# A change to a kernel

A Trainium2 kernel in raw Bass for eight cores. Each change is traced through the code before it is run; then its result is given, and at the end why.

## The inputs

From the reference program:

~~~python
kernel_name = 'mk_macaron_d1_jaxref_2048_2e7bca'
~~~

The reference program's inputs, by name, type and shape, before any split over the cores:

~~~text
L0_attn_u: float32 [4, 4096, 2048]
L0_attn_A_factors: float32 [8, 2, 2]
L0_attn_W_b_rank: float32 [2048, 64]
L0_attn_W_b_state: float32 [64, 256]
L0_attn_W_c_rank: float32 [256, 64]
L0_attn_W_c_model: float32 [64, 2048]
L0_attn_D_vec: float32 [2048]
L0_ffn_SU_ug: float32 [2048]
L0_ffn_SU_dp: float32 [8192]
L0_ffn_Wscale_ug: float32 [16384]
L0_ffn_Wscale_dp: float32 [2048]
L0_ffn_W_up: float32 [8192, 2048]
L0_ffn_W_gate: float32 [8192, 2048]
L0_ffn_W_down: float32 [2048, 8192]
~~~

## The kernel

This version passes the check below. Parts that the changes do not touch are left out, as marked.

~~~python
import contextlib
import numpy as np
import concourse.bass as bass
import concourse.mybir as mybir
from concourse.bass_utils import run_bass_kernel_spmd
F32 = mybir.dt.float32
BF16 = mybir.dt.bfloat16
AF = mybir.ActivationFunctionType
OP = mybir.AluOpType
D = 2048
TOK = 2048
NS = 4
SC = 512
NKT = 16
II = 8192
NIT = 64
PB = 256
# ... lines 18 to 24 stand in the diff
_NC_CACHE = {}
def _had(n):
    h = np.array([[1.0]], dtype=np.float32)
    while h.shape[0] < n:
        h = np.block([[h, h], [h, -h]])
    return np.ascontiguousarray(h.astype(np.float32))
class Prog:
# ... lines 32 to 36 left out
    def tok(self, sem):
        return (sem, self.cnt.get(id(sem), 0))
    def _waits(self, eng, toks):
        ws = []
        for t in toks:
            if t is None:
# ... lines 43 to 47 left out
            assert val <= self.cnt.get(id(sem), 0)
            key = (eng, id(sem))
            if val > self.seen.get(key, 0):
                self.seen[key] = val
                ws.append((sem, val))
        return ws
    def st(self, eng, fn, waits=(), inc=True):
        ws = self._waits(eng, waits)
        if not inc:
            self.steps[eng].append((fn, ws, None))
            return None
        sem = self.sem[eng]
        self.cnt[id(sem)] = self.cnt.get(id(sem), 0) + 1
        self.steps[eng].append((fn, ws, (sem, 1)))
        return self.tok(sem)
    def dma(self, eng, sem, out, in_, waits=()):
        ws = self._waits(eng, [self.tok(sem)] + list(waits))
        self.cnt[id(sem)] = self.cnt.get(id(sem), 0) + 16
        self.steps[eng].append(
            (lambda e, o=out, i=in_: e.dma_start(out=o, in_=i), ws, (sem, 16)))
        return self.tok(sem)
def build_nc():
    nc = bass.Bass("TRN2", target_bir_lowering=False)
    def din(name, shape):
        return nc.dram_tensor(name, shape, F32, kind="ExternalInput").ap()
    def scr(name, shape, dt):
        return nc.dram_tensor(name, shape, dt, kind="Internal").ap()
    uT = din("uT", [D, TOK])
    outT = nc.dram_tensor("outT", [D, TOK], F32, kind="ExternalOutput").ap()
    wug = din("wug", [NIT, 128, 2 * NKT * 128])
# ... lines 78 to 82 left out
    a2 = din("a2", [2, 16])
# ... lines 84 to 92 left out
    x1s = scr("x1s", [D, TOK], F32)
    x2s = scr("x2s", [D, TOK], F32)
    tsc = scr("tsc", [2, NS, 128, NKT, SC], BF16)
    gsc = scr("gsc", [2, NS, 128, NIT, SC], BF16)
    fsc = scr("fsc", [4, 64, 128, 512], BF16)
    dsc = scr("dsc", [8, 128, NIT, 256], BF16)
    stack = contextlib.ExitStack()
    with stack:
        def SB(name, shape, dtype):
# ... lines 102 to 120 stand in the diff
        H128B = SB("H128B", [128, 128], BF16)
        HKB = SB("HKB", [128, 128], BF16)
        ONES = SB("ONES", [128, 128], BF16)
        WSCU = SB("WSCU", [128, 64], F32)
        WSCG = SB("WSCG", [128, 64], F32)
        SUDP = SB("SUDP", [128, 64], F32)
        WSC05 = SB("WSC05", [128, 16], F32)
        DCOL = SB("DCOL", [128, 16], F32)
        SUC = SB("SUC", [128, 16], F32)
        EPSB = SB("EPSB", [128, 2], F32)
        PS = [stack.enter_context(nc.psum_tensor(f"P{i}", [128, 512], F32))
              for i in range(8)]
# ... lines 133 to 143 stand in the diff
        sPT = [SEM(f"sPT{i}") for i in range(2)]
        sP2 = [SEM(f"sP2{i}") for i in range(2)]
        sFL = [SEM(f"sFL{i}") for i in range(2)]
        sFL2 = [SEM(f"sFM{i}") for i in range(2)]
        sFS = [SEM(f"sFS{i}") for i in range(4)]
        sC = [SEM(f"sC{i}") for i in range(12)]
        block = stack.enter_context(nc.Block())
        ps_free = [[] for _ in range(8)]
        uTr = uT.rearrange("(k p) t -> p k t", p=128)
        x1r = x1s.rearrange("(k p) t -> p k t", p=128)
        x2r = x2s.rearrange("(k p) t -> p k t", p=128)
        def item(pos, n=1):
            return R[:, pos * 4096:(pos + n) * 4096]
# ... lines 157 to 161 left out
        t_suc = p.dma("scalar", sC[0], SUC[:, :], sucols)
        t_h128 = p.dma("gpsimd", sC[1], H128B[:, :], h128)
        t_hk = p.dma("gpsimd", sC[2], HKB[:, :], hk)
        t_wscu = p.dma("scalar", sC[3], WSCU[:, :], wscu_d)
        t_wscg = p.dma("scalar", sC[4], WSCG[:, :], wscg_d)
        t_sudp = p.dma("scalar", sC[5], SUDP[:, :], sudp_d)
        t_wsdp = p.dma("scalar", sC[6], WSC05[:, :], wscdp_d)
        t_dcol = p.dma("scalar", sC[7], DCOL[:, :], dcol_d)
        loads = []
        ring = {"next": 0}
# ... lines 172 to 209 stand in the diff
            bg.append([g, now[0]])
        def tick(us):
            now[0] += us
            for b in list(bg):
                if b[1] <= now[0]:
                    d = next(b[0], "end")
                    if d == "end":
                        bg.remove(b)
                    else:
                        b[1] = now[0] + (d or 0.0)
        def drain():
            while bg:
                tick(1000.0)
        def mm_group(bank, cols, pairs, waits, part=128):
            n = len(pairs)
            tok = None
            for k, (l, r) in enumerate(pairs):
                tok = p.st("tensor", lambda e, l=l, r=r, k=k: e.matmul(
                    PS[bank][0:part, cols[0]:cols[1]], l, r,
                    start=(k == 0), stop=(k == n - 1)),
                    waits if k == 0 else (), inc=(k == n - 1))
            return tok
        class Set:
            def __init__(self, x, xc, xa, rs, i, banks):
                self.X, self.XC, self.A, self.RS, self.i = x, xc, xa, rs, i
                self.b0, self.b1 = banks
# ... lines 236 to 257 stand in the diff
            c, b = (1.0, 0) if mix else (2048.0, 1)
            t = p.st("scalar", lambda e: e.activation(
                S.RS, PS[S.b0][:, PB:2 * PB], AF.Sqrt, bias=EPSB[:, b:b + 1], scale=c),
                [t_v, t_eps, S.rs_free])
            ps_free[S.b0] = [t, t_xc]
            t = p.st("vector", lambda e: e.reciprocal(S.RS, S.RS), [t])
            yield 3.0
            return t_xc, t_v, t
        def transform(S, f, blk, t_xc, t_v, t_rs):
            XC, A = S.XC, S.A
            t_ev = None
            for g in range(8):
                b = S.b1
                c0 = g * 2 * PB
                t = None
                for k in range(2):
                    kt = 2 * g + k
                    t = p.st("tensor", lambda e, b=b, k=k, kt=kt: e.matmul(
                        PS[b][:, k * PB:(k + 1) * PB], HP[:, kt * 128:(kt + 1) * 128],
                        XC[:, kt * PB:(kt + 1) * PB], start=True, stop=True),
                        [t_xc, t_hp, ps_free[b]] if k == 0 else (), inc=(k == 1))
                t_ev = p.st("vector", lambda e, b=b, c0=c0: e.tensor_tensor(
                    A[:, c0:c0 + 2 * PB].rearrange("p (k t) -> p k t", k=2),
                    PS[b][:, :].rearrange("p (k t) -> p k t", k=2),
                    bc(S.RS, 2), OP.mult), [t, t_v, t_rs])
                ps_free[b] = [t_ev]
                t_pe = t
                yield
            S.rs_free = [t_ev]
            src, dst = A, XC
            tl = [t_ev, t_pe]
            for dc in (8, 4, 2, 1):
                sv = src.rearrange("p (n h w) -> p n h w", h=2, w=dc * PB)
# ... lines 291 to 296 stand in the diff
                src, dst = dst, src
                yield
            S.xc_free = [t2]
            s, h = blk // 2, blk % 2
            t = p.dma("sync", sPT[S.i], tsc[f][s][:, :, h * PB:(h + 1) * PB], k3(A), [t2])
            S.a_free = [t]
            t_tok[f][s].append(t)
        def prep_first(S, blk):
            t_x = p.dma("sync", sPX[S.i], k3(S.X), uTr[:, :, blk * PB:(blk + 1) * PB],
                        [S.x_free])
            yield 25.0
            t_xc, t_v, t_rs = yield from norm(S, t_x, False)
            S.x_free = [t_xc]
            yield from transform(S, 0, blk, t_xc, t_v, t_rs)
        def prep_mixed(S, blk):
            s = blk // 2
            X, XC, A = S.X, S.XC, S.A
            t_x = p.dma("sync", sPX[S.i], k3(X), x1r[:, :, blk * PB:(blk + 1) * PB],
# ... lines 315 to 325 stand in the diff
            S.a_free = [t]
            yield 3.0
            SP = SPAD[:, S.i * PB:(S.i + 1) * PB]
            t_sp = p.st("scalar", lambda e: e.copy(SP[0:64, :], PS[S.b1][0:64, 0:PB]),
                        [t, t_zero, spad_free[S.i]])
            ps_free[S.b1] = [t_sp]
            t_d = None
            for kt in range(NKT):
                t_d = p.st("vector", lambda e, kt=kt: e.scalar_tensor_tensor(
                    X[:, kt * PB:(kt + 1) * PB], A[:, kt * PB:(kt + 1) * PB],
                    DCOL[:, kt:kt + 1], X[:, kt * PB:(kt + 1) * PB],
                    OP.mult, OP.add), [t_xn, t_dcol] if kt == 0 else ())
                if kt % 4 == 3:
                    yield
            S.a_free = [t, t_d]
            t_x2 = None
            for g in range(8):
                b = S.b1
                c0 = g * 2 * PB
                for k in range(2):
                    kt = 2 * g + k
# ... lines 347 to 353 stand in the diff
                ps_free[b] = [t_x2]
                yield
            spad_free[S.i] = t
            t_st = p.dma("sync", sP2[S.i], x2r[:, :, blk * PB:(blk + 1) * PB], k3(X),
                         [t_x2])
            x2_tok[s].append(t_st)
            yield 3.0
            t_xc, t_v, t_rs = yield from norm(S, t_x2, False)
            S.x_free = [t_xc, t_st]
            yield from transform(S, 1, blk, t_xc, t_v, t_rs)
        spad_free = [None, None]
        t_tok = [[[] for _ in range(NS)] for _ in range(2)]
# ... lines 366 to 382 stand in the diff
            ltok = [None] * len(units)
            def load(n):
                k, db, g = units[n]
                j = n % 2
                if k == 1:
                    ltok[n] = p.dma(
                        "gpsimd", sFL[j], fin[j].rearrange("p (c d) -> p c d", c=8),
                        wdr[:, g * 8:(g + 1) * 8, db * 512:(db + 1) * 512],
                        [in_free[j]])
                else:
                    v = fsc[db].rearrange("c q d -> (c q d)").rearrange(
                        "(q t d) -> q t d", q=128, t=64)
                    ltok[n] = p.dma(
                        "sync", sFL2[j], fin[j].rearrange("p (t d) -> p t d", t=8),
                        v[:, g * 8:(g + 1) * 8, :], [in_free[j], st1[db]])
            load(0)
            yield 15.0
            for n, (k, db, g) in enumerate(units):
# ... lines 401 to 405 left out
                for i in range(8):
# ... lines 407 to 411 left out
                    t_ev = p.st("scalar", lambda e, b=b, i=i, j=j: e.copy(
                        fou[j][:, i * 512:(i + 1) * 512], PS[b][:, :]),
                        [t, out_tok[j]])
                    ps_free[b] = [t_ev]
                    yield 1.5
                in_free[j] = [t]
                if k == 1:
                    out_tok[j] = [p.dma(
                        "sync", sFS[2 * j],
                        fsc[db][g * 8:(g + 1) * 8].rearrange("c p d -> p c d"),
                        fou[j].rearrange("p (c d) -> p c d", c=8), [t_ev])]
                    st1[db].append(out_tok[j][0])
                else:
                    ov = fou[j].rearrange("p (t e d) -> p e t d", t=8, e=2)
                    out_tok[j] = []
                    for h in range(2):
                        out_tok[j].append(p.dma(
                            "sync", sFS[2 * j + h],
# ... lines 430 to 452 stand in the diff
                          wcr.rearrange("(r p) c -> p r c", p=128))
            yield 15.0
            t_m = None
            c1_free = []
            for l in range(8):
                pt = PM[:, l * 256:(l + 1) * 256]
# ... lines 459 to 482 stand in the diff
                        PS[6][:, h * 64:(h + 1) * 64],
# ... lines 484 to 516 stand in the diff
            pos = seq["n"] % NITEM
            seq["n"] += n
# ... lines 519 to 595 stand in the diff
                if i >= len(units):
                    return
                s, dp = units[i]
                for h in range(2):
                    k = (2 * i + h) % 4
                    d0 = (2 * dp + h) * 128
# ... lines 602 to 608 stand in the diff
                    before(s)
                    for j in range(2 if s + 1 < NS else 0):
                        gpos[s + 1].append(g_load(f, s + 1, j))
                if i + 1 < len(units):
                    x_load(i + 1)
                u = unit["n"]
                unit["n"] = u + 1
                bk = [2 * (u % 2), 2 * (u % 2) + 1]
                tok = None
                for q in range(4):
                    n = nload["n"]
                    nload["n"] = n + 1
                    slot = n % NRING
                    W = RING[:, slot * 4096:(slot + 1) * 4096]
                    for tl in range(16):
                        t = q * 16 + tl
                        gp, t_G = gpos[s][t // 8]
                        c1 = gp * 4096 + (t % 8) * SC
                        for h in range(2):
                            c0 = tl * 256 + h * 128
                            tok = p.st("tensor", lambda e, b=bk[h], c0=c0, W=W, c1=c1, t=t:
                                       e.matmul(PS[b][:, :], W[:, c0:c0 + 128],
                                                R[:, c1:c1 + SC],
                                                start=(t == 0), stop=(t == NIT - 1)),
                                       [ring_tok[n], t_G,
                                        ps_free[bk[h]] if t == 0 else None],
                                       inc=(h == 1 and tl % 8 == 7))
                        if tl % 8 == 7 and dp == 7:
                            item_free[gp] = [tok]
                            if s + 1 < NS and t < 48:
# ... lines 639 to 645 stand in the diff
                    k = (2 * i + h) % 4
                    dt = 2 * dp + h
                    xs = XS[:, k * SC:(k + 1) * SC]
                    t_x = p.st("vector", lambda e, b=bk[h], xs=xs, dt=dt:
                               e.scalar_tensor_tensor(
                                   xs, PS[b][:, :], WSC05[:, dt:dt + 1], xs,
                                   OP.mult, OP.add), [tok, xload[(f, i, h)], t_vec])
                    ps_free[bk[h]] = [t_x]
                    tk = p.dma("sync", sXS[k], xout[dt * 128:(dt + 1) * 128,
# ... lines 655 to 662 stand in the diff
        t_hp = None
        for k in range(NKT):
            t_hp = p.st("vector", lambda e, k=k: e.tensor_scalar(
                HP[:, k * 128:(k + 1) * 128], H128B[:, :], SUC[:, k:k + 1], None,
                OP.mult), [t_suc, t_h128] if k == 0 else ())
        t_v1 = p.st("vector", lambda e: e.tensor_tensor(
            WSCU[:, :], WSCU[:, :], SUDP[:, :], OP.mult), [t_wscu, t_sudp])
        t_v1 = p.st("vector", lambda e: e.tensor_single_scalar(
# ... lines 671 to 711 stand in the diff
            def mk(nm):
                def body(eng):
                    for fn, ws, inc in p.steps[nm]:
                        for sem, val in ws:
                            eng.wait_ge(sem, val)
                        if fn is not None:
                            ins = fn(eng)
                            if inc is not None:
                                ins.then_inc(inc[0], inc[1])
# ... lines 721 to 724 left out
def _prep_host(inputs):
# ... lines 726 to 730 left out
    wug = np.empty((64, 128, 2, 16, 128), f32)
    wug[:, :, 0] = wu.transpose(1, 3, 2, 0)
    wug[:, :, 1] = wg.transpose(1, 3, 2, 0)
    wug = wug.reshape(64, 128, 4096)
# ... lines 735 to 744 left out
    A = np.asarray(inputs["L0_attn_A_factors"], f32)
    a2 = np.ascontiguousarray(A.transpose(1, 0, 2).reshape(2, 16))
# ... lines 747 to 783 left out
~~~

## The check

Each version is built for the chip and then run in the instruction-level simulator with its race detector on. The run must end, and the outputs must be finite and agree with the reference within bounds. A version can fail by a data race, a semaphore race, a deadlock, NaN or inf, wrong values, a read of memory that it has not written, or a refusal by the build. The simulator fills memory that was never written with NaN and refuses most reads of bytes that still belong to an earlier tile.

## Change 1, to the kernel above

~~~diff
--- before.py
+++ after.py
@@ -18,7 +18,8 @@
 NBLK = TOK // PB
 NRING = 4
 NITEM = 10
-FIRST = (0, 16, 24, 30)
+NSLAB = 3
+FIRST = (20, 32)
 MM = 0.216
 C8192 = 1.0 / float(np.sqrt(8192.0))
 EPS = 1e-5
@@ -102,19 +103,21 @@
             return stack.enter_context(nc.sbuf_tensor(name, shape, dtype))
         def SEM(name):
             return stack.enter_context(nc.semaphore(name))
-        R = SB("R", [128, NITEM * 4096], BF16)
-        RING = SB("RING", [128, NRING * 4096], BF16)
+        BIG = SB("BIG", [128, 79872], BF16)
+        RING = BIG[:, 0:NRING * 4096]
+        R = BIG[:, NRING * 4096:57344]
+        SL = BIG[:, 57344:69632]
+        SUMS = BIG[:, 69632:75776]
+        XS = BIG[:, 75776:79872].bitcast(F32)
+        WT = [XS[:, 0:512], XS[:, 512:1024]]
+        YT = XS[:, 1024:1536]
+        SIL = BIG[:, 75776 + 3072:79872]
         PXF = SB("PXF", [128, NKT * PB], F32)
         PXC = SB("PXC", [128, NKT * PB], BF16)
         PXA = SB("PXA", [128, NKT * PB], BF16)
-        QXF = SB("QXF", [128, NKT * PB], F32)
-        QXC = SB("QXC", [128, NKT * PB], BF16)
-        QXA = SB("QXA", [128, NKT * PB], BF16)
         PRS = SB("PRS", [128, 2 * PB], F32)
         SPAD = SB("SPAD", [128, 2 * PB], BF16)
-        GST = SB("GST", [128, 6 * SC], BF16)
-        SIL = SB("SIL", [128, 2 * SC], BF16)
-        XS = SB("XS", [128, 4 * SC], F32)
+        GST = SB("GST", [128, 4 * SC], BF16)
         HP = SB("HP", [128, NKT * 128], BF16)
         GP = SB("GP", [128, D], BF16)
         WBRB = SB("WBRB", [128, NKT * 64], BF16)
@@ -133,11 +136,11 @@
         p = Prog()
         p.sem = {"scalar": SEM("eS"), "vector": SEM("eV"), "gpsimd": SEM("eG"),
                  "tensor": SEM("ePE")}
-        sRU = [SEM(f"sRU{i}") for i in range(NRING)]
+        sRU = [SEM(f"sRU{i}") for i in range(NSLAB)]
         sRD = [SEM(f"sRD{i}") for i in range(NRING)]
-        sG = [SEM(f"sG{i}") for i in range(6)]
+        sG = [SEM(f"sG{i}") for i in range(4)]
         sGL = [SEM(f"sGL{i}") for i in range(NITEM)]
-        sTL = [SEM(f"sTL{i}") for i in range(NS)]
+        sTL = [[SEM(f"sTL{c}{i}") for i in range(4)] for c in range(2)]
         sXL = [SEM(f"sXL{i}") for i in range(4)]
         sXS = [SEM(f"sXS{i}") for i in range(4)]
         sPX = [SEM(f"sPX{i}") for i in range(2)]
@@ -172,38 +175,23 @@
         ring_tok = []
         ring_free = [None] * NRING
         dn_tok = [[] for _ in range(8)]
-        def ring_emit():
+        def ring_emit(limit):
             n = ring["next"]
-            if n >= len(loads):
+            if n >= limit:
                 return
-            while loads[n][0] == "D" and not fold_done[0]:
+            while not fold_done[0]:
                 tick(2.0)
             ring["next"] = n + 1
             slot = n % NRING
-            dst = RING[:, slot * 4096:(slot + 1) * 4096]
-            kind, a, b = loads[n]
-            if kind == "U":
-                ring_tok.append(p.dma("gpsimd", sRU[slot], dst, wug[a],
-                                      [ring_free[slot]]))
-            else:
-                ring_tok.append(p.dma(
-                    "sync", sRD[slot], dst.rearrange("p (t d) -> p t d", t=16),
-                    dsc[a][:, b * 16:(b + 1) * 16, :],
-                    [ring_free[slot], dn_tok[a]]))
-        def ring_done(n, tok):
-            ring_free[n % NRING] = tok
-            ring_emit()
-        u_order = []
-        for t in range(NIT):
-            u_order.append((t, [s for s in range(NS) if t >= FIRST[s]]))
-        for t in range(FIRST[NS - 1]):
-            u_order.append((t, [s for s in range(NS) if t < FIRST[s]]))
-        u_last = [max(i for i, (t, ps) in enumerate(u_order) if s in ps)
-                  for s in range(NS)]
+            a, b = loads[n]
+            ring_tok.append(p.dma(
+                "sync", sRD[slot],
+                RING[:, slot * 4096:(slot + 1) * 4096].rearrange("p (t d) -> p t d", t=16),
+                dsc[a][:, b * 16:(b + 1) * 16, :], [ring_free[slot], dn_tok[a]]))
         d_order = [(s, dp, q) for s in range(NS) for dp in range(8) for q in range(4)]
+        DN = len(d_order)
         for _ in range(2):
-            loads += [("U", t, None) for t, _ in u_order]
-            loads += [("D", dp, q) for _, dp, q in d_order]
+            loads += [(dp, q) for _, dp, q in d_order]
         bg = []
         now = [0.0]
         def put(g):
@@ -236,22 +224,31 @@
                 self.x_free, self.xc_free, self.a_free, self.rs_free = [], [], [], []
         def k3(ap):
             return ap.rearrange("p (k t) -> p k t", k=NKT)
+        def kh(ap):
+            return ap.rearrange("p (k t) -> p k t", k=8)
+        def hf(ap, h):
+            return ap[:, h * 8 * PB:(h + 1) * 8 * PB]
         def bc(ap, n):
             return ap.unsqueeze(1).to_broadcast([128, n, PB])
         def norm(S, t_x, mix):
             X, XC, A = S.X, S.XC, S.A
-            t = p.st("scalar", lambda e: e.copy(A, X), [t_x, S.a_free])
-            yield 5.5
+            for h in range(2):
+                t = p.st("scalar", lambda e, h=h: e.copy(hf(A, h), hf(X, h)),
+                         [t_x, S.a_free])
+                yield 3.0
             t = mm_group(S.b0, (0, PB), [(ONES[:, :], A[:, k * PB:(k + 1) * PB])
                                       for k in range(NKT)],
                          [t, t_ones, ps_free[S.b0]])
             yield 3.0
-            t_xc = p.st("vector", lambda e: e.tensor_tensor(
-                k3(XC), k3(X), bc(PS[S.b0][:, 0:PB], NKT), OP.subtract),
-                [t, t_x, S.xc_free])
-            yield 6.5
-            t = p.st("scalar", lambda e: e.activation(A, XC, AF.Square), [t_xc, t])
-            yield 5.5
+            t_mm = t
+            for h in range(2):
+                t_xc = p.st("vector", lambda e, h=h: e.tensor_tensor(
+                    kh(hf(XC, h)), kh(hf(X, h)), bc(PS[S.b0][:, 0:PB], 8), OP.subtract),
+                    [t_mm, t_x, S.xc_free])
+                yield 4.0
+                t = p.st("scalar", lambda e, h=h: e.activation(
+                    hf(A, h), hf(XC, h), AF.Square), [t_xc, t_mm])
+                yield 3.0
             t_v = mm_group(S.b0, (PB, 2 * PB), [(ONES[:, :], A[:, k * PB:(k + 1) * PB])
                                              for k in range(NKT)], [t])
             yield 3.0
@@ -291,6 +288,7 @@
                 dv = dst.rearrange("p (n h w) -> p n h w", h=2, w=dc * PB)
                 t1 = p.st("vector", lambda e, sv=sv, dv=dv: e.tensor_tensor(
                     dv[:, :, 0, :], sv[:, :, 0, :], sv[:, :, 1, :], OP.add), tl)
+                yield
                 t2 = p.st("vector", lambda e, sv=sv, dv=dv: e.tensor_tensor(
                     dv[:, :, 1, :], sv[:, :, 0, :], sv[:, :, 1, :], OP.subtract))
                 tl = [t2]
@@ -315,11 +313,12 @@
                         [S.x_free, x1_tok[s]])
             yield 25.0
             t_xc, t_v, t_rs = yield from norm(S, t_x, True)
-            t_xn = p.st("vector", lambda e: e.tensor_tensor(
-                k3(A), k3(XC), bc(S.RS, NKT), OP.mult), [t_v, t_rs])
+            for h in range(2):
+                t_xn = p.st("vector", lambda e, h=h: e.tensor_tensor(
+                    kh(hf(A, h)), kh(hf(XC, h)), bc(S.RS, 8), OP.mult), [t_v, t_rs])
+                yield 3.5
             S.rs_free = [t_xn]
             S.xc_free = [t_xn]
-            yield 6.5
             t = mm_group(S.b1, (0, PB), [(WBRB[:, k * 64:(k + 1) * 64],
                                        A[:, k * PB:(k + 1) * PB]) for k in range(NKT)],
                          [t_xn, t_wbrb, ps_free[S.b1]], part=64)
@@ -347,7 +346,7 @@
                     t = p.st("tensor", lambda e, b=b, k=k, kt=kt: e.matmul(
                         PS[b][:, k * PB:(k + 1) * PB], GP[:, kt * 128:(kt + 1) * 128],
                         SP, start=True, stop=True),
-                        [t_sp, t_gp, ps_free[b]] if k == 0 else (), inc=(k == 1))
+                        [t_sp, gp_tok[0], ps_free[b]] if k == 0 else (), inc=(k == 1))
                 t_x2 = p.st("vector", lambda e, b=b, c0=c0: e.tensor_tensor(
                     X[:, c0:c0 + 2 * PB], X[:, c0:c0 + 2 * PB], PS[b][:, :], OP.add),
                     [t, t_d])
@@ -366,17 +365,20 @@
         x1_tok = [[] for _ in range(NS)]
         x2_tok = [[] for _ in range(NS)]
         S0 = Set(PXF[:, :], PXC[:, :], PXA[:, :], PRS[:, 0:PB], 0, (6, 7))
-        S1 = Set(QXF[:, :], QXC[:, :], QXA[:, :], PRS[:, PB:2 * PB], 1, (5, 4))
+        S1 = Set(BIG[:, 28672:36864].bitcast(F32), BIG[:, 36864:40960],
+                 BIG[:, 40960:45056], PRS[:, PB:2 * PB], 1, (5, 4))
+        S2 = Set(BIG[:, 57344:65536].bitcast(F32), BIG[:, 65536:69632],
+                 BIG[:, 69632:73728], PRS[:, PB:2 * PB], 1, (5, 4))
         def in_turn(gens):
             for g in gens:
                 yield from g
         def fold():
             wdr = wdn.rearrange("(c p) d -> p c d", p=128)
-            qx = QXF[:, :].bitcast(BF16)
+            qx = PXF[:, :].bitcast(BF16)
             fin = [qx[:, 0:4096], qx[:, 4096:8192]]
-            fou = [QXC[:, :], QXA[:, :]]
-            in_free = [list(S1.x_free), list(S1.x_free)]
-            out_tok = [list(S1.xc_free), list(S1.a_free)]
+            fou = [PXC[:, :], PXA[:, :]]
+            in_free = [list(S0.x_free), list(S0.x_free)]
+            out_tok = [list(S0.xc_free), list(S0.a_free)]
             st1 = [[] for _ in range(4)]
             units = [(1, db, g) for db in range(4) for g in range(8)]
             units += [(2, db, g) for db in range(4) for g in range(8)]
@@ -430,23 +432,24 @@
                             dsc[2 * db + h][:, g * 8:(g + 1) * 8, :], ov[:, h, :, :],
                             [t_ev]))
                         dn_tok[2 * db + h].append(out_tok[j][h])
-            S1.x_free = in_free[0] + in_free[1]
-            S1.xc_free, S1.a_free = list(out_tok[0]), list(out_tok[1])
+            S0.x_free = in_free[0] + in_free[1]
+            S0.xc_free, S0.a_free = list(out_tok[0]), list(out_tok[1])
             fold_done[0] = True
         fold_done = [False]
         def mixer_consts():
             PM = PXF[0:2, 0:2048]
             WCM = PXF[0:64, 2048:4096]
-            C1 = XS[0:2, 512:768]
-            ATC = XS[0:2, 768:784]
-            WBS = XS[:, 1024:1152]
-            WCR = XS[:, 1152:1280]
-            T1C = XS[:, 1280:1408]
-            KTC = XS[0:64, 1408:1472]
-            MC = XS[:, 1536:2048]
+            FC = PXC[:, :].bitcast(F32)
+            C1 = FC[0:2, 512:768]
+            ATC = FC[0:2, 768:784]
+            WBS = FC[:, 1024:1152]
+            WCR = FC[:, 1152:1280]
+            T1C = FC[:, 1280:1408]
+            KTC = FC[0:64, 1408:1472]
+            MC = FC[:, 1536:2048]
             t_pm = p.dma("sync", sPX[0], PM, pmat, [S0.x_free])
             t_wcm = p.dma("sync", sC[11], WCM, wcm, [S0.x_free])
-            t_at = p.dma("sync", sC[8], ATC, a2)
+            t_at = p.dma("sync", sC[8], ATC, a2, [S0.xc_free])
             t_wbs = p.dma("sync", sC[9], WBS.rearrange("p (r c) -> p r c", r=2),
                           wbsT.rearrange("(r p) c -> p r c", p=128))
             t_wcr = p.dma("sync", sC[10], WCR.rearrange("p (r c) -> p r c", r=2),
@@ -459,24 +462,24 @@
                 t = p.st("tensor", lambda e, l=l, pt=pt: e.matmul(
                     PS[6][0:2, 0:256], ATC[:, 2 * l:2 * l + 2], pt,
                     start=True, stop=True), [t_pm, t_at, ps_free[6]])
-                yield 3.0
+                yield 2.0
                 t = p.st("vector", lambda e: e.tensor_copy(C1, PS[6][0:2, 0:256]),
                          [t, c1_free])
                 ps_free[6] = [t]
-                yield 3.0
+                yield 2.0
                 for h in range(2):
                     t_c = p.st("tensor", lambda e, h=h, pt=pt: e.matmul(
                         PS[7][:, h * 256:(h + 1) * 256], C1[:, h * 128:(h + 1) * 128],
                         pt, start=True, stop=True), [t, ps_free[7]], inc=(h == 1))
                 c1_free = [t_c]
-                yield 3.0
+                yield 2.0
                 if l == 0:
                     t_m = p.st("vector", lambda e: e.tensor_copy(MC, PS[7][:, :]), [t_c])
                 else:
                     t_m = p.st("vector", lambda e: e.tensor_tensor(
                         MC, MC, PS[7][:, :], OP.mult), [t_c, t_m])
                 ps_free[7] = [t_m]
-                yield 3.0
+                yield 2.0
             for h in range(2):
                 for r in range(2):
                     t = p.st("tensor", lambda e, h=h, r=r: e.matmul(
@@ -484,33 +487,33 @@
                         MC[:, r * 256 + h * 128:r * 256 + (h + 1) * 128],
                         WBS[:, r * 64:(r + 1) * 64], start=(r == 0), stop=(r == 1)),
                         [t_m, t_wbs, ps_free[6]], inc=(h == 1 and r == 1))
-            yield 3.0
+            yield 2.0
             t = p.st("vector", lambda e: e.tensor_copy(T1C, PS[6][:, 0:128]), [t])
             ps_free[6] = [t]
-            yield 3.0
+            yield 2.0
             for r in range(2):
                 t_k = p.st("tensor", lambda e, r=r: e.matmul(
                     PS[7][0:64, 0:64], WCR[:, r * 64:(r + 1) * 64],
                     T1C[:, r * 64:(r + 1) * 64], start=(r == 0), stop=(r == 1)),
                     [t, t_wcr, ps_free[7]], inc=(r == 1))
-            yield 3.0
+            yield 2.0
             t_kt = p.st("vector", lambda e: e.tensor_copy(KTC, PS[7][0:64, 0:64]), [t_k])
             ps_free[7] = [t_kt]
-            yield 3.0
+            yield 2.0
             for q in range(4):
                 W = WCM[:, q * 512:(q + 1) * 512]
                 t = p.st("tensor", lambda e, W=W: e.matmul(
                     PS[6][0:64, :], KTC, W, start=True, stop=True),
                     [t_wcm, t_kt, ps_free[6]])
-                yield 4.0
+                yield 2.0
                 gp_tok[0] = p.st("vector", lambda e, q=q: e.tensor_copy(
                     GP[0:64, q * 512:(q + 1) * 512], PS[6][0:64, :]), [t, t_zero])
                 ps_free[6] = [gp_tok[0]]
                 yield
+            gp_tok.append(True)
             S0.x_free = [t, t_c]
-            xs_free[0] = [t, t_k, t_c]
+            S0.xc_free = [t, t_k, t_c]
         gp_tok = [None]
-        xs_free = [[]]
         item_free = [[] for _ in range(NITEM)]
         seq = {"n": 0}
         def take(n):
@@ -519,77 +522,197 @@
             return pos
         unit = {"n": 0}
         nload = {"n": 0}
-        sil_free = [None, None]
-        gst_tok = [None] * 6
+        gst_tok = [None] * 4
         g_store = {}
         xload = {}
-        def t_load(f, s):
-            pos = take(2)
-            tok = p.dma("sync", sTL[s],
-                        item(pos, 2).rearrange("p (k t) -> p k t", k=NKT),
-                        tsc[f][s], [item_free[pos], item_free[pos + 1], t_tok[f][s]])
-            return pos, tok
+        tmp = {"w": [None, None], "y": None, "s1": None, "s2": None, "n": 0, "xs": []}
+        t7_free = [[], []]
+        sl_free = [[] for _ in range(NSLAB)]
+        sum_free = [[], []]
+        def t7(c, j):
+            c0 = (7 * c + j) * 4096
+            return BIG[:, c0:c0 + 4096]
+        def t7_build(f, c, toks):
+            tk = {}
+            for i, (j, s, h) in enumerate(((1, 0, 0), (4, 1, 1), (5, 1, 0), (6, 0, 1))):
+                tk[j] = p.dma("sync", sTL[c][i], kh8(t7(c, j)),
+                              tsc[f][2 * c + s][:, 8 * h:8 * h + 8, :],
+                              [t7_free[c], t_tok[f][2 * c + s]])
+            yield 20.0
+            for o, a, b, op in ((0, 1, 4, OP.add), (2, 5, 4, OP.subtract),
+                                (3, 6, 1, OP.subtract), (5, 5, 1, OP.add),
+                                (6, 6, 4, OP.add)):
+                for h in range(2):
+                    tk[o] = p.st("vector", lambda e, o=o, a=a, b=b, op=op, h=h:
+                                 e.tensor_tensor(
+                                     t7(c, o)[:, h * 2048:(h + 1) * 2048],
+                                     t7(c, a)[:, h * 2048:(h + 1) * 2048],
+                                     t7(c, b)[:, h * 2048:(h + 1) * 2048], op),
+                                 [tk[a], tk[b], t7_free[c]])
+                    yield
+            toks[c] = tk
+        def kh8(ap):
+            return ap.rearrange("p (k t) -> p k t", k=8)
+        def strassen(banks, n, a, b, wa, wb, us, done):
+            A, C, B, Dk = banks
+            i = tmp["n"]
+            tmp["n"] = i + 1
+            W, Y = WT[i % 2], YT
+            tok = {}
+            def prod(j, bank, acc, more):
+                for k in range(n):
+                    tok[j] = p.st("tensor", lambda e, k=k, l=a(j, k), r=b(j, k): e.matmul(
+                        PS[bank][:, :], l, r,
+                        start=(k == 0 and not acc), stop=(k == n - 1),
+                        skip_group_check=True),
+                        ([ps_free[bank] if not acc else None, wa(j), wb(j)] + more)
+                        if k == 0 else (), inc=(k == n - 1))
+                tick(us)
+            def add(o, x, y, op, waits):
+                return p.st("vector", lambda e: e.tensor_tensor(o, x, y, op), waits)
+            prod(1, A, False, [])
+            prod(3, C, False, [])
+            t_s3 = p.st("scalar", lambda e: e.copy(W, PS[C][:, :]),
+                        [tok[3], tmp["w"][i % 2], tmp["xs"]])
+            prod(4, B, False, [])
+            t_w = add(W, PS[B][:, :], W, OP.add, [tok[4], t_s3])
+            t_s1 = add(Y, PS[A][:, :], W, OP.add, [tok[1], t_w, tmp["y"], tmp["xs"]])
+            prod(6, Dk, False, [])
+            t_y = add(Y, PS[Dk][:, :], Y, OP.add, [tok[6], t_s1])
+            ps_free[Dk] = [t_y]
+            prod(5, C, True, [t_s3])
+            t_z = add(W, W, PS[C][:, :], OP.subtract, [tok[5], t_s1])
+            ps_free[C] = [t_z]
+            done("12", tok[5], C)
+            prod(2, B, True, [t_w])
+            t_22 = add(Y, Y, PS[B][:, :], OP.subtract, [tok[2], t_y])
+            ps_free[B] = [t_22]
+            done("21", tok[2], B)
+            done("22", t_22, Y)
+            prod(7, A, True, [t_s1])
+            t_11 = add(W, PS[A][:, :], W, OP.add, [tok[7], t_z])
+            ps_free[A] = [t_11]
+            done("11", t_11, W)
+            tmp["w"][i % 2] = [t_11]
+            return [Dk, B, C, A], tok[7]
         def g_load(f, s, j):
             pos = take(1)
             toks = [g_store[(f, s, t)] for t in range(8 * j, 8 * j + 8)]
             tok = p.dma("sync", sGL[pos], item(pos).rearrange("p (t c) -> p t c", t=8),
                         gsc[f][s][:, 8 * j:8 * j + 8, :], [item_free[pos]] + toks)
             return pos, tok
-        def u_phase(f, tpos, gpos):
-            for i, (t, parts) in enumerate(u_order):
-                n = nload["n"]
-                nload["n"] = n + 1
-                while ring["next"] <= n:
-                    ring_emit()
-                slot = n % NRING
-                W = RING[:, slot * 4096:(slot + 1) * 4096]
-                for s in parts:
-                    if tpos[s] is None:
-                        while len(t_tok[f][s]) < 2:
-                            tick(5.0)
-                        tpos[s] = t_load(f, s)
-                    pos, t_T = tpos[s]
-                    T = item(pos, 2)
-                    u = unit["n"]
-                    unit["n"] = u + 1
-                    bu, bgt = 2 * (u % 2) + 1, 2 * (u % 2)
-                    tt = {}
-                    for which, b in ((1, bgt), (0, bu)):
-                        for k in range(NKT):
-                            c0 = which * 2048 + k * 128
-                            tok = p.st("tensor", lambda e, b=b, c0=c0, k=k, W=W, T=T: e.matmul(
-                                PS[b][:, :], W[:, c0:c0 + 128], T[:, k * SC:(k + 1) * SC],
-                                start=(k == 0), stop=(k == NKT - 1)),
-                                [ring_tok[n], t_T, ps_free[b]] if k == 0 else (),
-                                inc=(k == NKT - 1))
-                            if k % 8 == 7:
-                                tick(8 * MM)
-                        tt[which] = tok
-                    sl = u % 2
-                    ssl = SIL[:, sl * SC:(sl + 1) * SC]
-                    t_sil = p.st("scalar", lambda e, b=bgt, ssl=ssl, t=t: e.activation(
-                        ssl, PS[b][:, :], AF.Silu, scale=WSCG[:, t:t + 1]),
-                        [tt[1], sil_free[sl], t_wscg])
-                    ps_free[bgt] = [t_sil]
-                    gs = u % 6
-                    gsl = GST[:, gs * SC:(gs + 1) * SC]
-                    t_g = p.st("vector", lambda e, b=bu, ssl=ssl, gsl=gsl, t=t:
-                               e.scalar_tensor_tensor(
-                                   gsl, PS[b][:, :], WSCU[:, t:t + 1], ssl,
-                                   OP.mult, OP.mult),
-                               [tt[0], t_sil, t_vec, gst_tok[gs]])
-                    ps_free[bu] = [t_g]
-                    sil_free[sl] = t_g
-                    gst_tok[gs] = p.dma("sync", sG[gs], gsc[f][s][:, t, :], gsl, [t_g])
-                    g_store[(f, s, t)] = gst_tok[gs]
-                    if i == u_last[s]:
-                        item_free[pos] = [tok]
-                        item_free[pos + 1] = [tok]
-                        for _ in range(2 if s < 3 else 0):
-                            gpos[0].append(g_load(f, 0, len(gpos[0])))
-                    elif t >= 44 and s == 0 and len(gpos[0]) < 2:
-                        gpos[0].append(g_load(f, 0, len(gpos[0])))
-                ring_done(n, tok)
+        def u_phase(f, t7_tok, need, gpos):
+            order = [(t, [0] if t < FIRST[f] else [0, 1]) for t in range(NIT)]
+            order += [(t, [1]) for t in range(FIRST[f])]
+            last = [max(i for i, (t, cs) in enumerate(order) if c in cs) for c in range(2)]
+            sl_tok = [None] * len(order)
+            sm_tok = [None] * len(order)
+            def slab(i):
+                k = i % NSLAB
+                return SL[:, k * 4096:(k + 1) * 4096]
+            def load(i):
+                if i < len(order):
+                    sl_tok[i] = p.dma("gpsimd", sRU[i % NSLAB], slab(i),
+                                      wug[order[i][0]], [sl_free[i % NSLAB]])
+            def sums(i):
+                if i >= len(order):
+                    return
+                L = slab(i)
+                U = SUMS[:, (i % 2) * 3072:(i % 2) * 3072 + 3072]
+                q = [L[:, x * 1024:(x + 1) * 1024] for x in range(4)]
+                u = [U[:, x * 1024:(x + 1) * 1024] for x in range(3)]
+                tk = {3: sl_tok[i], 4: sl_tok[i]}
+                for j, o, x, y, op in ((1, u[0], q[0], q[3], OP.add),
+                                       (2, u[1], q[2], q[3], OP.add),
+                                       (6, q[2], q[2], q[0], OP.subtract),
+                                       (5, u[2], q[0], q[1], OP.add),
+                                       (7, q[1], q[1], q[3], OP.subtract)):
+                    tk[j] = p.st("vector", lambda e, o=o, x=x, y=y, op=op: e.tensor_tensor(
+                        o, x, y, op),
+                        [sl_tok[i], sum_free[i % 2], tk.get(2) if j == 6 else None,
+                         tk.get(5) if j == 7 else None])
+                    sm_tok[i] = (tk, {1: u[0], 2: u[1], 5: u[2], 3: q[0], 4: q[3],
+                                      6: q[2], 7: q[1]})
+                    yield
+            for i in range(3):
+                load(i)
+            for _ in sums(0):
+                pass
+            banks = [0, 1, 2, 3]
+            slot7 = {1: 0, 2: 1, 3: 2, 4: 3, 5: 4, 6: 5, 7: 6}
+            for i, (t, cs) in enumerate(order):
+                tk, wp = sm_tok[i]
+                for c in cs:
+                    if t7_tok[c] is None:
+                        need(c)
+                    if c == cs[-1]:
+                        put(sums(i + 1))
+                    n = unit["n"]
+                    unit["n"] = n + 1
+                    g1 = GST[:, (2 * n % 4) * SC:(2 * n % 4 + 1) * SC]
+                    g2 = GST[:, (2 * n % 4 + 1) * SC:(2 * n % 4 + 2) * SC]
+                    si = [SIL[:, 0:SC], SIL[:, SC:2 * SC]]
+                    cb = {}
+                    def mul(src, sl, g, x, key, slot):
+                        tg = p.st("vector", lambda e, t=t: e.scalar_tensor_tensor(
+                            g, src, WSCU[:, t:t + 1], sl, OP.mult, OP.mult),
+                            x + [t_vec, gst_tok[slot]])
+                        tmp[key] = tg
+                        return tg
+                    def done(name, tok, where):
+                        if name == "12":
+                            cb["12"] = (tok, where)
+                        elif name == "21":
+                            cb["s1"] = p.st("scalar", lambda e, t=t: e.activation(
+                                si[0], PS[where][:, :], AF.Silu, scale=WSCG[:, t:t + 1]),
+                                [tok, tmp["s1"], t_wscg])
+                            ps_free[where].append(cb["s1"])
+                        elif name == "22":
+                            ts = p.st("scalar", lambda e, t=t: e.activation(
+                                si[1], where, AF.Silu, scale=WSCG[:, t:t + 1]),
+                                [tok, tmp["s2"], t_wscg])
+                            tmp["y"] = [ts]
+                            tc, C = cb["12"]
+                            cb["g2"] = mul(PS[C][:, :], si[1], g2, [tc, ts], "s2",
+                                           2 * n % 4 + 1)
+                            ps_free[C].append(cb["g2"])
+                        else:
+                            cb["g1"] = mul(where, si[0], g1, [tok, cb["s1"]], "s1",
+                                           2 * n % 4)
+                    banks, tok = strassen(
+                        banks, 8,
+                        lambda j, k: wp[j][:, k * 128:(k + 1) * 128],
+                        lambda j, k: t7(c, slot7[j])[:, k * SC:(k + 1) * SC],
+                        lambda j: tk[j], lambda j: t7_tok[c][slot7[j]], 8 * MM, done)
+                    tmp["w"][(tmp["n"] - 1) % 2] = [cb["g1"]]
+                    for h, key, g in ((0, "g1", g1), (1, "g2", g2)):
+                        sl = 2 * n % 4 + h
+                        gst_tok[sl] = p.dma("sync", sG[sl], gsc[f][2 * c + h][:, t, :], g,
+                                            [cb[key]])
+                        g_store[(f, 2 * c + h, t)] = gst_tok[sl]
+                    if i == last[c]:
+                        t7_free[c] = [tok]
+                        if c == 0:
+                            for r in range(NRING):
+                                ring_free[r] = [tok]
+                                ring_emit(f * DN + r + 1)
+                            for pos in range(3):
+                                item_free[pos] = [tok]
+                                gpos[0].append(g_load(f, 0, pos))
+                        else:
+                            for pos in range(3, NITEM):
+                                item_free[pos] = [tok]
+                                if pos < 8:
+                                    gpos[0].append(g_load(f, 0, pos))
+                sl_free[i % NSLAB] = [tok]
+                sum_free[i % 2] = [tok]
+                while i + 1 < len(order) and (sm_tok[i + 1] is None
+                                              or len(sm_tok[i + 1][0]) < 7):
+                    tick(2.0)
+                load(i + 3)
+            tmp["xs"] = []
+            x_first[0] = [tmp["s1"], tmp["s2"]]
+        x_first = [[]]
         def d_phase(f, xin, xin_tok, xout, out_tok, gpos, before, ahead):
             units = [(s, dp) for s in range(NS) for dp in range(8)]
             def x_load(i):
@@ -602,7 +725,7 @@
                     xload[(f, i, h)] = p.dma(
                         "sync", sXL[k], XS[:, k * SC:(k + 1) * SC],
                         xin[d0:d0 + 128, s * SC:(s + 1) * SC],
-                        [p.tok(sXS[k]), xs_free[0], xin_tok[s]])
+                        [p.tok(sXS[k]), x_first[0], xin_tok[s]])
             x_load(0)
             for i, (s, dp) in enumerate(units):
                 if dp == 0:
@@ -639,7 +762,8 @@
                                 gpos[s + 1].append(g_load(f, s + 1, 2 + t // 8))
                         if tl % 4 == 3:
                             tick(8 * MM)
-                    ring_done(n, tok)
+                    ring_free[slot] = tok
+                    ring_emit((f + 1) * DN)
                     if s == NS - 1:
                         ahead(dp, q)
                 for h in range(2):
@@ -655,8 +779,6 @@
                                                     s * SC:(s + 1) * SC], xs, [t_x])
                     if out_tok is not None:
                         out_tok[s].append(tk)
-        for _ in range(4):
-            ring_emit()
         first = [prep_first(S0 if b % 2 == 0 else S1, b) for b in range(NBLK)]
         next(first[0])
         next(first[1])
@@ -671,41 +793,62 @@
             WSCU[:, :], WSCU[:, :], C8192, OP.mult), [t_v1])
         t_vec = p.st("vector", lambda e: e.tensor_single_scalar(
             WSC05[:, :], WSC05[:, :], 0.5, OP.mult), [t_wsdp])
-        put(first[0])
-        put(first[1])
+        put(in_turn([first[0], first[2]]))
+        put(in_turn([first[1], first[3]]))
         drain()
         t_wbrb = p.dma("gpsimd", sC[1], WBRB[:, :], wbr)
         def side0():
-            yield from in_turn([first[b] for b in (2, 4, 6)])
-            yield from mixer_consts()
-        def side1():
-            yield from in_turn([first[b] for b in (3, 5, 7)])
+            yield from in_turn([first[4], first[6]])
             yield from fold()
         put(side0())
-        put(side1())
-        tpos = [None] * NS
+        put(in_turn([first[5], first[7]]))
+        toks = [None, None]
+        for _ in t7_build(0, 0, toks):
+            pass
+        def need(f, c, S):
+            while len(t_tok[f][2 * c]) < 2 or len(t_tok[f][2 * c + 1]) < 2:
+                tick(2.0)
+            t7_free[c] += S.x_free + S.xc_free + S.a_free if S else []
+            put(t7_build(f, c, toks))
+            while toks[c] is None:
+                tick(2.0)
         gpos = [[] for _ in range(NS)]
-        u_phase(0, tpos, gpos)
-        t_gp = gp_tok[0]
-        tpos = [None] * NS
+        u_phase(0, toks, lambda c: need(0, c, S1), gpos)
+        sl = [x for k in sl_free + sum_free for x in k]
+        S2.x_free, S2.xc_free, S2.a_free = list(sl), list(sl), list(sl)
+        S2.rs_free = list(S1.rs_free)
         def mix_part(s):
             def late(g):
                 yield 10.0
                 yield from g
-            put(late(prep_mixed(S0, 2 * s)))
-            put(late(prep_mixed(S1, 2 * s + 1)))
+            if s < 3:
+                put(late(prep_mixed(S0, 2 * s)))
+                put(late(prep_mixed(S2, 2 * s + 1)))
+            else:
+                put(late(in_turn([prep_mixed(S0, 2 * s), prep_mixed(S0, 2 * s + 1)])))
         def before(s):
-            if s >= 1:
+            if s == 0:
+                put(mixer_consts())
+            else:
+                while len(gp_tok) < 2:
+                    tick(2.0)
                 mix_part(s - 1)
-        def ahead(dp, q):
-            for s in range(3):
-                if tpos[s] is None and len(t_tok[1][s]) == 2 and (
-                        s < 1 or (dp == 7 and q >= s)) and (s == 0 or tpos[s - 1]):
-                    tpos[s] = t_load(1, s)
-        d_phase(0, uT, [[] for _ in range(NS)], x1s, x1_tok, gpos, before, ahead)
+        d_phase(0, uT, [[] for _ in range(NS)], x1s, x1_tok, gpos, before,
+                lambda dp, q: None)
+        drain()
         mix_part(NS - 1)
+        for k in range(NSLAB):
+            sl_free[k] = S2.x_free + S2.xc_free
+        sum_free = [list(S2.a_free), list(S2.a_free)]
+        tmp["xs"] = [p.tok(x) for x in sXS]
+        t7_free[0] = list(ring_free) + item_free[0] + item_free[1] + item_free[2]
+        t7_free[1] = [x for i in item_free[3:] for x in i]
+        toks = [None, None]
+        seq["n"] = 0
+        for _ in t7_build(1, 0, toks):
+            pass
         gpos = [[] for _ in range(NS)]
-        u_phase(1, tpos, gpos)
+        u_phase(1, toks, lambda c: need(1, c, None), gpos)
         d_phase(1, x2s, x2_tok, outT, None, gpos, lambda s: None, lambda dp, q: None)
         p.st("sync", None, [p.tok(x) for x in sXS], inc=False)
         for name in p.steps:
~~~

### Trace

1. Hunks in order.
- Constants: `NSLAB = 3`, `FIRST = (20, 32)`.
- SBUF: `R`, `RING`, `XS` and `SIL` become views of `BIG`; `SL`, `SUMS`, `WT`, `YT` are new; `QX*` are removed; `GST` has 4 slots.
- Semaphores: `sRU` 3, `sG` 4, `sTL` 2×4.
- `ring_emit(limit)` loads only `dsc`.
- `norm` and `t_xn` work in halves; a `yield` is added in `transform`.
- `t_gp` becomes `gp_tok[0]`.
- `S1` and `S2` live in `BIG`, banks (5, 4); `fold` moves to S0's buffers.
- The `mixer_consts` scratch moves from `XS` to `PXC`.
- New `t7_build`, `strassen` (banks 0-3) and `u_phase`.
- `d_phase`: `x_first`, `ring_emit((f + 1) * DN)`.
- The main sequence is reordered.

2. Space. Removed bf16 elements per partition: R 40960, RING 16384, QX* 16384, SIL 1024, XS 4096 and 1024 of GST, 79872 in all. `BIG` adds 79872, so the total is unchanged.

3. Map of `BIG`, in elements. `t7(0, ·)` is 0..28672, over RING and items 0-2. `t7(1, ·)` is 28672..57344, over items 3-9 and S1. `SL` is 57344..69632 and `SUMS` 69632..75776; S2 covers 57344..73728. `WT[0]`, `WT[1]` and `YT` are XS slots 0, 1 and 2. `SIL` starts at 78848, which is XS slot 3.

4. `norm` halves. The second scalar copy carries the later count of `eS`, and the scalar queue is strict FIFO, so `mm_group` waiting on `t` covers both copies. Each Square waits on its own `t_xc` and on `t_mm`, the last reader of `A`. The bank release `[t, t_xc]` holds the second half's token.

5. `t7_build(0, 0)`. `drain()` has finished blocks 0-3, so `t_tok[0][0]` and `t_tok[0][1]` hold two tokens each. The DMAs give slot 1 = B11, 4 = B22, 5 = B21, 6 = B12. The sums give slot 0 = B11+B22, 2 = B21−B22 (printed `5, 4, subtract`), 3 = B12−B11, 5 = B21+B11, 6 = B12+B22. Here B(s,h) is token block s, k-half h, from `(j, s, h)`. Do the in-place writes race earlier vector reads? The write of slot 5 half 0 follows the read by `o=2` on the in-order vector queue. It reads only DMA data, waited for through `tk[a], tk[b]`. In half 1, `tk[5]` is already half 0's token. This closes the reads; for the half-0 write after the read by `o=2` there is only the queue order, and no wait.

6. Algebra, with T(s,h) and q0..q3 taken as Wu lo, Wu hi, Wg lo, Wg hi from `wug[:, :, 0] = wu`. Bank A holds M1 = (q0+q3)(T00+T11). C holds M3 = q0(T10−T11). B holds M4 = q3(T01−T00). After `prod(5, C, True)`, C = q0·T10 − q0·T11 + (q0+q1)·T11 = q0·T10 + q1·T11, the up product for s=1, which feeds `g2`. After `prod(2, B, True)`, B = q3·T01 + q2·T00, the gate for s=0. W = M1+M7+M4+M3−(M3+M5), the standard C11. Y = M1+M3+M4+M6−(M4+M2), the standard C22. The signs agree. The bf16 rounding of the sums adds error; the bounds are not printed.

7. PSUM. The accumulating products use `start=False` on a bank whose bits the first group set. The Trainium skill, "PSUM — Partial Sum Buffer", allows a synchronised read in the middle of a group. Bank C: the scalar read `t_s3` precedes `prod(5)`, and later readers are all vector. Bank B: `t_22` (vector) and `cb["s1"]` (scalar Silu of `PS[where]`) both wait only on `tok[2]` for that bank. `t_22` waits `[tok[2], t_y]`; the Silu waits `[tok, tmp["s1"], t_wscg]`. Neither waits on the other. The same page warns that a ScalarE read and a VectorE read of one bank × quadrant collide, reads against reads included. Both start on the same increment of `ePE`, over all 128 partitions of bank 2 in the first call. Nothing orders this pair.

8. Closures in `u_phase`. `mul` binds `g`, `src` and `sl` as its own arguments and `t` by default. `done` binds `where` per call, and `si` has the same views every trip. In `prod`, `bank`, `acc` and `n` belong to the call. No late binding is harmful.

9. First `sums(0)`. Waits: `sl_tok`, `sum_free`, and `tk[2]`/`tk[5]` before the in-place writes. `q[2]` is rewritten at j=6 after its read at j=2, with a wait. The loop test `len(sm_tok[i + 1][0]) < 7` ends once keys 3, 4, 1, 2, 6, 5, 7 exist. `load(i + 3)` waits `sl_free = [tok]`, the last matmul, which itself waited `tk[7]`. `sums(i+1)` uses parity (i+1)%2, released at the end of trip i−1.

10. First scale reads. `WSCU` is written by `t_v1`; `mul` waits `t_vec`, a later count of `eV`, so it is covered.

11. `Y` and `W` reuse. `tmp["y"] = [ts]` guards the next `t_s1`; `tmp["w"]` holds `g1`; `SIL` halves are guarded by `tmp["s1"]` and `tmp["s2"]`. At the move to `d_phase`, `x_first` holds the last `g1` and `g2`. The last `g1` is the final vector step, and `g2` waited `ts`. All XS slots are free by then.

12. f=1 entry. `tmp["xs"]` guards `t_s3` and `t_s1`. The first Silu into `SIL` (XS slot 3) follows `t_s3` on the scalar queue, whose wait on all `sXS` tokens has already passed, so it is covered. `t7_free` collects the ring and item tokens. `t7_build(1, 0)` runs after `drain()`, with blocks 0-5 done.

13. Items. With f=0, the loads at `last[0]` = 63 call `take(1)` for positions 0, 1, 2, then 3..7 at `last[1]` = 83, matching `pos`. `seq["n"] = 0` repeats this for f=1. Items 8 and 9 receive `item_free = [tok]` as well. The ring emits four loads at `last[0]`, then continues in `d_phase` up to the limit 128 or 256.

14. `mixer_consts`. `t_at` now waits `S0.xc_free`, which covers fold's stores from `PXC`. `t_wbs` and `t_wcr` write `PXC` with no waits of their own, but they are issued on the sync sequencer after the wait that precedes `t_at`. The vector writes of `C1` and `MC` follow matmuls that wait `t_at`. `S0.xc_free = [t, t_k, t_c]` covers the later reuse. `GP` and `SPAD` zeroing (`t_zero`) is in lines left out.

15. S1 to `t7(1, ·)`. `need` adds S1's three free lists after blocks 4-7 are stored. S2 shares `sPX[1]`, `sPT[1]` and `RS` with S1; `p.dma` waits the semaphore's previous token and `rs_free` is copied.

16. Weighing. Space, algebra, semaphores and SBUF aliasing close on printed lines. The pair in step 7 stays open: the scalar Silu and the vector `t_22` read the same PSUM bank, both released by `tok[2]`, in every `strassen` call from the first. On the chip this is a bank collision, and it arrives before any output value is compared. Whether the race detector flags two reads is not stated in the Trainium skill. If it does not, the version may pass or fail on bf16 error. The forecast is a data race in the form of a PSUM bank conflict.

Verdict before the run: it fails with a data race (chance of passing: 42 in 100).

### Result

The version failed with a data race.

~~~text
PsumBankConflict: PSUM bank conflict (core 0): DVE READ(P2) and the earlier Activation READ(P2) both use PSUM bank 2, partitions 0-31, and nothing orders them: the earlier instruction is Activation instruction #28 and engine DVE is only synchronized with Activation instructions through #27.
Prior Instruction I-3397 : ACT Activation out=[dt.bfloat16@BIG_set+78848:[[79872, 128], [1, 512]]] in=[dt.float32@P2_set:[[512, 128], [1, 512]], 0, dt.float32@WSCG_set:[[64, 128], [1, 1]], 0] func=ActivationFunctionType.Silu  update:S[eS]++1
Current Instruction I-6591 : DVE TensorTensor out=[dt.float32@BIG_set+38912:[[39936, 128], [1, 512]]] in=[dt.float32@BIG_set+38912:[[39936, 128], [1, 512]], dt.float32@P2_set:[[512, 128], [1, 512]]] op=AluOpType.subtract  update:S[eV]++1
~~~

## Trying a fix

Step 7 found this pair. The Activation I-3397 is the Silu under `name == "21"`, and the DVE subtract I-6591 is `t_22`; both read bank 2, released by `tok[2]`. The repair must order one after the other: handing `t_22` to the callback does so in both phases.

~~~diff
--- before.py
+++ after.py
@@ -588,5 +588,5 @@
             t_22 = add(Y, Y, PS[B][:, :], OP.subtract, [tok[2], t_y])
             ps_free[B] = [t_22]
-            done("21", tok[2], B)
+            done("21", t_22, B)
             done("22", t_22, Y)
             prod(7, A, True, [t_s1])
~~~

The Silu now waits for `t_22`, which itself waited for `tok[2]`, so the matmul and the vector read both precede it. No cycle arises: `t_22` depends only on scalar steps issued earlier, and the next writer of the bank still waits for both readers. Banks A, C and Dk show no second unordered pair. A left-out bank choice in `fold`, a later aliasing race or the bf16 error of the sums could still fail the run. Chance of passing: 72 in 100.

The patched version passed the check.

The pass confirms the missing order: the Silu now waits for `t_22`, so the two reads of bank B cannot overlap (the patched version was not run on a chip). This cures the fault. It gives up the Silu's freedom to start before `t_y` and `t_22`. The other place to mend is the wait list of `t_22`: with the callback called first, `t_22` could wait for the Silu instead.

## Why change 1 failed

The rule comes from the Trainium skill, "PSUM — Partial Sum Buffer": two engines on one bank × quadrant at the same time collide, reads against reads included. In the old `u_phase` the Silu read bank `bgt` and the vector step read bank `bu`, which were separate banks. By that page, where the two reads overlap in time, a chip would raise `PSUM_COLLISION` and the colliding readers would mostly get wrong data.

The trace in hindsight. The forecast was right, and step 7 decided it. The doubt in step 16, whether the race detector flags two reads of one bank, is settled: it does. The doubt in step 6 over bf16 rounding of the sums is settled for the simulator check, since the patched version keeps the same sums and passed. Step 14 left `t_zero` to lines left out, and step 6 took the layout of `wu` and `wg` from partly printed host code.

To carry over. When a change gives one PSUM bank two consumers on different engines, such as a ScalarE activation and a VectorE op released by the same matmul token, check that a wait, direct or through other steps, orders one after the other wherever they share a quadrant. Reads by two engines of the same bank × quadrant collide when they overlap in time, and a shared release list for the next writer does not order them.
